# Reordering of the pair-sum placement against the last feature group in the GpSimd stream of the second layer

A Trainium2 kernel in raw Bass, reviewed for correctness before it was run.

## The reference

~~~python
import numpy as np
import jax
import jax.numpy as jnp
def _softmax(x, axis=-1):
    return jax.nn.softmax(x, axis=axis)
def _gelu(x):
    return jax.nn.gelu(x, approximate=True)
def _silu(x):
    return jax.nn.silu(x)
def _sigmoid(x):
    return jax.nn.sigmoid(x)
def _layernorm(x, axis=-1, eps=1e-05):
    m = jnp.mean(x, axis=axis, keepdims=True)
    v = jnp.var(x, axis=axis, keepdims=True)
    return (x - m) / jnp.sqrt(v + eps)
def _scatter_add(tgt, idx, src, axis=0):
    return tgt.at[idx].add(src)
def _segment_sum(src, seg, n):
    return jax.ops.segment_sum(src, seg, n)
kernel_name = 'mk_prb_d2_jaxref_r8_cd4c79'
def setup_inputs(seed: int=0):
    np.random.seed(seed)
    _w = jnp.asarray
    def _L0_attn_setup():
        import jax, jax.numpy as jnp
        import numpy as np
        B, N = (2, 256)
        H, R = (8, 64)
        IN_DIM, OUT_DIM = (64, 64)
        D = IN_DIM + OUT_DIM
        INIT = 1.0
        key = jax.random.key(seed)
        k1, k2, k3, k4 = jax.random.split(key, 4)
        x = jax.random.normal(k1, (B, N, D), dtype=jnp.float32)
        Wq = jax.random.normal(k2, (H * R, D), dtype=jnp.float32) * (INIT / np.sqrt(H * R * D))
        Wk = jax.random.normal(k3, (H * R, D), dtype=jnp.float32) * (INIT / np.sqrt(H * R * D))
        Wv = jax.random.normal(k4, (H * D, D), dtype=jnp.float32) * (INIT / np.sqrt(H * D * D))
        Wk = Wk.at[:, -1].set(0.0)
        rows = np.arange(1, H + 1) * D - 1
        Wv = Wv.at[rows, :IN_DIM].set(0.0)
        return {'x': x, 'Wq': Wq, 'Wk': Wk, 'Wv': Wv}
    _L0_attn_in = _L0_attn_setup()
    def _L0_ffn_setup():
        import jax, jax.numpy as jnp
        import numpy as np
        NUM_EXPERTS = 8
        CAPACITY = 80
        key = jax.random.key(seed)
        ks = jax.random.split(key, 5)
        D, E, F = (128, NUM_EXPERTS, 512)
        inputs = jax.random.normal(ks[0], (2, 256, D), dtype=jnp.float32)
        gate_w = jax.random.normal(ks[1], (D, E), dtype=jnp.float32) * 0.02
        gate_b = jnp.zeros((E,), dtype=jnp.float32)
        w1 = jax.random.normal(ks[2], (E, D, F), dtype=jnp.float32) * 0.02
        b1 = jnp.zeros((E, F), dtype=jnp.float32)
        w2 = jax.random.normal(ks[3], (E, F, D), dtype=jnp.float32) * 0.02
        b2 = jnp.zeros((E, D), dtype=jnp.float32)
        return {'inputs': inputs, 'gate_w': gate_w, 'gate_b': gate_b, 'w1': w1, 'b1': b1, 'w2': w2, 'b2': b2}
    _L0_ffn_in = _L0_ffn_setup()
    def _L1_attn_setup():
        import jax, jax.numpy as jnp
        import numpy as np
        EPS_RHO = 1e-08
        EPS_DEN = 1e-09
        def _rho_signed_sqrt(x):
            return jnp.sqrt(jax.nn.relu(x) + EPS_RHO) - jnp.sqrt(jax.nn.relu(-x) + EPS_RHO)
        key = jax.random.key(seed)
        ks = jax.random.split(key, 8)
        B, N, C, A = (2, 64, 128, 64)
        s_c = 1.0 / np.sqrt(C)
        s_a = 1.0 / np.sqrt(A)
        return {'X': jax.random.normal(ks[0], (B, N, C), jnp.float32), 'Wq': jax.random.normal(ks[1], (A, C), jnp.float32) * s_c, 'Wk': jax.random.normal(ks[2], (A, C), jnp.float32) * s_c, 'Wphi': jax.random.normal(ks[3], (A,), jnp.float32) * s_a, 'Wy_w': jax.random.normal(ks[4], (C, C), jnp.float32) * s_c, 'Wy_b': jax.random.normal(ks[5], (C,), jnp.float32) * s_c, 'We_w': jax.random.normal(ks[6], (C, A), jnp.float32) * s_a, 'We_b': jax.random.normal(ks[7], (C,), jnp.float32) * s_a}
    _L1_attn_in = _L1_attn_setup()
    def _L1_ffn_setup():
        import jax, jax.numpy as jnp
        import numpy as np
        B, S, H = (2, 128, 128)
        DFF = 256
        E = 8
        TOPK = 2
        def _expert_ffn(x, w1, b1, w2, b2, wg, bg, w3, b3):
            x1 = jnp.einsum('bsh,hf->bsf', x, w1) + b1
            x2 = jnp.einsum('bsh,hf->bsf', x, w2) + b2
            z = x1 * x2
            s = jax.nn.silu(jnp.einsum('bsf,fg->bsg', z, wg) + bg)
            return jnp.einsum('bsg,gh->bsh', s, w3) + b3
        key = jax.random.key(seed)
        ks = jax.random.split(key, 12)
        sc = 0.02
        return {'x': jax.random.normal(ks[0], (B, S, H), jnp.float32), 'gate_w': jax.random.normal(ks[1], (H, E), jnp.float32) * sc, 'gate_b': jnp.zeros((E,), jnp.float32), 'w1': jax.random.normal(ks[2], (E, H, DFF), jnp.float32) * sc, 'b1': jnp.zeros((E, DFF), jnp.float32), 'w2': jax.random.normal(ks[3], (E, H, DFF), jnp.float32) * sc, 'b2': jnp.zeros((E, DFF), jnp.float32), 'wg': jax.random.normal(ks[4], (E, DFF, DFF), jnp.float32) * sc, 'bg': jnp.zeros((E, DFF), jnp.float32), 'w3': jax.random.normal(ks[5], (E, DFF, H), jnp.float32) * sc, 'b3': jnp.zeros((E, H), jnp.float32)}
    _L1_ffn_in = _L1_ffn_setup()
    _d = {'L0_attn_x': _L0_attn_in['x'], 'L0_attn_Wq': _L0_attn_in['Wq'], 'L0_attn_Wk': _L0_attn_in['Wk'], 'L0_attn_Wv': _L0_attn_in['Wv'], 'L0_ffn_gate_w': _L0_ffn_in['gate_w'], 'L0_ffn_gate_b': _L0_ffn_in['gate_b'], 'L0_ffn_w1': _L0_ffn_in['w1'], 'L0_ffn_b1': _L0_ffn_in['b1'], 'L0_ffn_w2': _L0_ffn_in['w2'], 'L0_ffn_b2': _L0_ffn_in['b2'], 'L1_attn_Wq': _L1_attn_in['Wq'], 'L1_attn_Wk': _L1_attn_in['Wk'], 'L1_attn_Wphi': _L1_attn_in['Wphi'], 'L1_attn_Wy_w': _L1_attn_in['Wy_w'], 'L1_attn_Wy_b': _L1_attn_in['Wy_b'], 'L1_attn_We_w': _L1_attn_in['We_w'], 'L1_attn_We_b': _L1_attn_in['We_b'], 'L1_ffn_gate_w': _L1_ffn_in['gate_w'], 'L1_ffn_gate_b': _L1_ffn_in['gate_b'], 'L1_ffn_w1': _L1_ffn_in['w1'], 'L1_ffn_b1': _L1_ffn_in['b1'], 'L1_ffn_w2': _L1_ffn_in['w2'], 'L1_ffn_b2': _L1_ffn_in['b2'], 'L1_ffn_wg': _L1_ffn_in['wg'], 'L1_ffn_bg': _L1_ffn_in['bg'], 'L1_ffn_w3': _L1_ffn_in['w3'], 'L1_ffn_b3': _L1_ffn_in['b3']}
    _x0 = _d['L0_attn_x']
    _d['L0_attn_x'] = jax.random.normal(jax.random.fold_in(jax.random.key(seed), 1), (4, 512, 128), dtype=_x0.dtype)
    del _x0
    return _d
def reference(L0_attn_x, L0_attn_Wq, L0_attn_Wk, L0_attn_Wv, L0_ffn_gate_w, L0_ffn_gate_b, L0_ffn_w1, L0_ffn_b1, L0_ffn_w2, L0_ffn_b2, L1_attn_Wq, L1_attn_Wk, L1_attn_Wphi, L1_attn_Wy_w, L1_attn_Wy_b, L1_attn_We_w, L1_attn_We_b, L1_ffn_gate_w, L1_ffn_gate_b, L1_ffn_w1, L1_ffn_b1, L1_ffn_w2, L1_ffn_b2, L1_ffn_wg, L1_ffn_bg, L1_ffn_w3, L1_ffn_b3):
    def _L0_attn_ref(x, Wq, Wk, Wv):
        import jax, jax.numpy as jnp
        import numpy as np
        B, N = (2, 256)
        H, R = (8, 64)
        IN_DIM, OUT_DIM = (64, 64)
        D = IN_DIM + OUT_DIM
        INIT = 1.0
        b, n, d = x.shape
        Q = (x @ Wq.T).reshape(b, n, H, R)
        K = (x @ Wk.T).reshape(b, n, H, R)
        V = (x @ Wv.T).reshape(b, n, H, d)
        attn = jnp.einsum('bnhr,bmhr->bhnm', Q, K)
        attn = jax.nn.softmax(attn, axis=-1)
        out = jnp.einsum('bhnm,bmhd->bnd', attn, V)
        return out
    def _L0_ffn_ref(inputs, gate_w, gate_b, w1, b1, w2, b2):
        import jax, jax.numpy as jnp
        import numpy as np
        NUM_EXPERTS = 8
        CAPACITY = 80
        D = inputs.shape[-1]
        tokens = inputs.reshape(-1, D)
        logits = tokens @ gate_w + gate_b
        probs = jax.nn.softmax(logits, axis=-1)
        expert_idx = jnp.argmax(probs, axis=-1)
        mask1 = jax.nn.one_hot(expert_idx, NUM_EXPERTS, dtype=jnp.float32)
        pos = jnp.sum(jnp.cumsum(mask1, axis=0) * mask1, axis=-1) - 1.0
        pos = pos.astype(jnp.int32)
        keep = (pos < CAPACITY).astype(jnp.float32)
        gate_prob = jnp.sum(probs * mask1, axis=-1)
        pos_oh = jax.nn.one_hot(pos, CAPACITY, dtype=jnp.float32)
        sec_mask = mask1[:, :, None] * pos_oh[:, None, :] * keep[:, None, None]
        combine_weights = sec_mask * gate_prob[:, None, None]
        dispatch = jnp.einsum('nec,nd->ecd', sec_mask, tokens)
        h = jax.nn.gelu(jnp.einsum('ecd,edf->ecf', dispatch, w1) + b1[:, None, :])
        expert_out = jnp.einsum('ecf,efd->ecd', h, w2) + b2[:, None, :]
        out = jnp.einsum('nec,ecd->nd', combine_weights, expert_out)
        return out.reshape(inputs.shape)
    def _L1_attn_ref(X, Wq, Wk, Wphi, Wy_w, Wy_b, We_w, We_b):
        import jax, jax.numpy as jnp
        import numpy as np
        EPS_RHO = 1e-08
        EPS_DEN = 1e-09
        def _rho_signed_sqrt(x):
            return jnp.sqrt(jax.nn.relu(x) + EPS_RHO) - jnp.sqrt(jax.nn.relu(-x) + EPS_RHO)
        q = jnp.einsum('bnc,ac->bna', X, Wq)
        k = jnp.einsum('bnc,ac->bna', X, Wk)
        Vy = jnp.einsum('bnc,dc->bnd', X, Wy_w) + Wy_b
        e = jax.nn.relu(_rho_signed_sqrt(q[:, :, None, :] + k[:, None, :, :]))
        scores = jnp.einsum('bija,a->bij', e, Wphi)
        m = jnp.max(scores, axis=-1, keepdims=True)
        ex = jnp.exp(scores - m)
        denom = jnp.sum(ex, axis=-1)
        part1 = jnp.einsum('bij,bjc->bic', ex, Vy)
        Ew = jnp.einsum('bij,bija->bia', ex, e)
        part2 = jnp.einsum('bia,ca->bic', Ew, We_w) + We_b * denom[..., None]
        return (part1 + part2) / (denom[..., None] + EPS_DEN)
    def _L1_ffn_ref(x, gate_w, gate_b, w1, b1, w2, b2, wg, bg, w3, b3):
        import jax, jax.numpy as jnp
        import numpy as np
        B, S, H = (2, 128, 128)
        DFF = 256
        E = 8
        TOPK = 2
        def _expert_ffn(x, w1, b1, w2, b2, wg, bg, w3, b3):
            x1 = jnp.einsum('bsh,hf->bsf', x, w1) + b1
            x2 = jnp.einsum('bsh,hf->bsf', x, w2) + b2
            z = x1 * x2
            s = jax.nn.silu(jnp.einsum('bsf,fg->bsg', z, wg) + bg)
            return jnp.einsum('bsg,gh->bsh', s, w3) + b3
        logits = jnp.einsum('bsh,he->bse', x, gate_w) + gate_b
        topv, topi = jax.lax.top_k(logits, TOPK)
        probs = jax.nn.softmax(topv, axis=-1)
        out = jnp.zeros_like(x)
        for e in range(E):
            we = jnp.sum(probs * (topi == e), axis=-1)
            y = _expert_ffn(x, w1[e], b1[e], w2[e], b2[e], wg[e], bg[e], w3[e], b3[e])
            out = out + we[..., None] * y
        return out
    x = L0_attn_x
    xn = _layernorm(x, axis=-1)
    x = x + _L0_attn_ref(xn, L0_attn_Wq, L0_attn_Wk, L0_attn_Wv) + _L0_ffn_ref(xn, L0_ffn_gate_w, L0_ffn_gate_b, L0_ffn_w1, L0_ffn_b1, L0_ffn_w2, L0_ffn_b2)
    xn = _layernorm(x, axis=-1)
    x = x + _L1_attn_ref(xn, L1_attn_Wq, L1_attn_Wk, L1_attn_Wphi, L1_attn_Wy_w, L1_attn_Wy_b, L1_attn_We_w, L1_attn_We_b) + _L1_ffn_ref(xn, L1_ffn_gate_w, L1_ffn_gate_b, L1_ffn_w1, L1_ffn_b1, L1_ffn_w2, L1_ffn_b2, L1_ffn_wg, L1_ffn_bg, L1_ffn_w3, L1_ffn_b3)
    return x
_drawn_inputs = setup_inputs
def setup_inputs(seed=0):
    import zlib
    import numpy as np
    out = dict(_drawn_inputs(seed))
    spreads = {'L0_ffn_gate_b': (0.0, 0.798),
     'L0_ffn_b1': (0.0, 0.8),
     'L0_ffn_b2': (0.0, 0.8),
     'L1_ffn_gate_b': (0.0, 0.267),
     'L1_ffn_b1': (0.0, 0.8),
     'L1_ffn_b2': (0.0, 0.8),
     'L1_ffn_bg': (0.0, 0.8),
     'L1_ffn_b3': (0.0, 0.8)}
    factors = {'L0_attn_Wq': 8.0,
     'L0_attn_Wk': 8.0,
     'L0_attn_Wv': 8.0,
     'L0_ffn_gate_w': 5.604,
     'L0_ffn_w1': 8.0,
     'L0_ffn_w2': 8.0,
     'L1_ffn_w1': 8.0,
     'L1_ffn_w2': 8.0,
     'L1_ffn_wg': 8.0,
     'L1_ffn_w3': 5.878,
     'L1_attn_Wk': 7.741,
     'L1_attn_Wphi': 8.0,
     'L1_attn_Wy_w': 5.062,
     'L1_attn_Wy_b': 5.221,
     'L1_attn_We_b': 4.089}
    for name, (base, spread) in spreads.items():
        noise = np.random.default_rng([zlib.crc32(name.encode()), seed]).standard_normal(out[name].shape)
        drawn = base * np.exp(spread * noise) if base else spread * noise
        out[name] = jnp.asarray(drawn.astype(out[name].dtype))
    for name, factor in factors.items():
        out[name] = (out[name] * factor).astype(out[name].dtype)
    return out
~~~

## The kernel before

This version passed the check below.

Parts that the change does not touch are left out, as marked.

~~~python
from contextlib import ExitStack
import math
import concourse.bass as bass
from concourse import mybir
F32 = mybir.dt.float32
BF16 = mybir.dt.bfloat16
F16 = mybir.dt.float16
F32R = mybir.dt.float32r
U32 = mybir.dt.uint32
ALU = mybir.AluOpType
ACT = mybir.ActivationFunctionType
AX = mybir.AxisListType
P = 128
B, N, D = 4, 512, 128
TOK = B * N
NT = TOK // P
TB = N // P
H, R = 8, 64
E = 8
CAP = 80
SLOTS = E * CAP
ST = SLOTS // P
F0 = 512
FT = F0 // P
DFF = 256
GT = DFF // P
A = 64
BLK = 64
PAIRS = BLK // 2
QUADS = 4
GROUPS = PAIRS // QUADS
LN_EPS = 1e-5
EPS_RHO = 1e-8
EPS_DEN = 1e-9
DV = D + 1
EX_LIFT = 15
REGION = 16192
DROPPED = 4096
# ... lines 39 to 70 left out
def layers_kernel(nc, x, wqk, wv, gate0_w, gate0_b, w1, b1, w2, b2,
# ... lines 72 to 78 left out
    with ExitStack() as ctx:
        def sb(name, shape, dt=F32):
            return ctx.enter_context(nc.sbuf_tensor(name, shape, dt))
# ... lines 82 to 103 left out
        g.scattered = ctx.enter_context(nc.semaphore("scattered"))
        g.expert_in = ctx.enter_context(nc.semaphore("expert_in"))
        g.disp = nc.dram_tensor("disp", (SLOTS, D), F32, kind="Internal").ap()
        g.eout = nc.dram_tensor("eout", (SLOTS, D), F32, kind="Internal").ap()
        g.x_tiles = x.rearrange("b (t p) d -> p (b t) d", p=P)
        g.out_tiles = out.rearrange("b (t p) d -> p (b t) d", p=P)
        with ExitStack() as first:
            def scratch(name, shape, dt=F32):
                return first.enter_context(nc.sbuf_tensor(name, shape, dt))
# ... lines 113 to 154 left out
def normalise_and_route(nc, g):
    with ExitStack() as ctx:
        def sb(name, shape, dt=F32):
            return ctx.enter_context(nc.sbuf_tensor(name, shape, dt))
        def sem(name):
            return ctx.enter_context(nc.semaphore(name))
# ... lines 161 to 174 left out
        psX = ctx.enter_context(nc.psum_tensor("psX", [P, 4, 512], F32))
        psL = ctx.enter_context(nc.psum_tensor("psL", [P, NT, E], F32))
        psC = ctx.enter_context(nc.psum_tensor("psC", [P, 2, NT, E], F32))
# ... lines 178 to 287 left out
def first_layer(nc, g, take):
    STEPS = H * TB
    with ExitStack() as ctx:
        def sem(name):
            return ctx.enter_context(nc.semaphore(name))
        def rounded(name, *shape):
            return ctx.enter_context(nc.sbuf_tensor(name, [P] + list(shape), F32R))
# ... lines 295 to 311 left out
        ps = ctx.enter_context(nc.psum_tensor("ps0", [P, 8, 512], F32))
        SB, TBK, PJ, AV, VB = (0, 1), (2, 3), 4, 5, (6, 7)
        VALUES_AT = {1: 0, 3: 2, 5: 4, 7: 6, 10: 1, 11: 3, 13: 5, 15: 7}
        VALUES = list(VALUES_AT.values())
        QK_AT, Q_HI, K_HI, Q_LO, K_LO = 0, 1, 2, 2, 3
        STAGE_AT = H * TB - 6
        LAG_T, LAG_LO = 3, 4
        AV_AT = (8, 9, 10, 10)
# ... lines 320 to 334 left out
        ROWS_AT, GELU_AT = 17, 23
        UP_AT = {18: (0, 1), 19: (2, 3), 20: (4, 5), 21: (6, 7)}
        DOWN_AT = {25: (0, 1), 26: (2, 3), 27: (4, 5), 28: (6, 7)}
        SCATTERS_FIRST, CONSTANTS_AT, GATHERS_AT = 3, 16, 2
        OUT_AT = 7
        DRAIN = OUT_AT + 3
# ... lines 341 to 526 left out
        def _(pe):
# ... lines 528 to 635 left out
            row(B, drain=True)
def prepare_constants(pool, g, made, prep, part):
    v = g.sel[:].rearrange("p g c (h a) -> p g c h a", h=2)
    if part == 0:
        pool.memset(g.sel[:], 0.0).then_inc(made, 1)
    elif part == 1:
        pool.memset(g.mask_c, 1.0).then_inc(made, 1)
        pool.memset(g.phi_cols[:], 0.0)
        pool.memset(g.weT[:, D:DV], 0.0)
# ... lines 645 to 650 left out
    elif part < 3 + GROUPS:
        gg = part - 3
        if gg == 0:
            pool.wait_ge(made, 2)
        for half in range(2):
            if half:
# ... lines 657 to 662 left out
    elif part == 3 + GROUPS:
        pool.affine_select(out=g.mask_c, in_=g.mask_c, compare_op=ALU.is_ge, fill=0.0, base=-16,
                           pattern=[[-32, QUADS]], channel_multiplier=1).then_inc(made, 1)
    elif part == 4 + GROUPS:
        pool.wait_ge(made, 3)
        pool.affine_select(out=g.mask_c, in_=g.mask_c, compare_op=ALU.is_ge, fill=0.0, base=31,
                           pattern=[[32, QUADS]], channel_multiplier=-1).then_inc(made, 1)
def second_route(nc, g, take):
    with ExitStack() as ctx:
        def sb(name, shape, dt=F32):
            return ctx.enter_context(nc.sbuf_tensor(name, shape, dt))
        def sem(name):
            return ctx.enter_context(nc.semaphore(name))
# ... lines 676 to 681 left out
        psX = ctx.enter_context(nc.psum_tensor("psX1", [P, 4, 512], F32))
        psL = ctx.enter_context(nc.psum_tensor("psL1", [P, NT, E], F32))
        psP = ctx.enter_context(nc.psum_tensor("psP1", [P, 3, 512], F32))
# ... lines 685 to 789 left out
def second_layer(nc, g, sb):
    x1, xnT, ident = g.x1, g.xnT, g.ident
    share = g.share[:].rearrange("p t e -> p (t e)")
    MB = TOK // BLK
    BB = N // BLK
    ON_POOL = [2, 2, 2, 2, 2, 2, 2, 2]
    ON_DVE = [1, 0, 1, 1, 0, 1, 1, 0]
    ON_ACT = [QUADS - d - p for d, p in zip(ON_DVE, ON_POOL)]
    HUGE = 3.4028234663852886e38
    BANKS = 3
    with ExitStack() as ctx:
        def sem(name):
            return ctx.enter_context(nc.semaphore(name))
# ... lines 803 to 818 left out
        ps = ctx.enter_context(nc.psum_tensor("ps2", [P, 8, 512], F32))
# ... lines 820 to 826 left out
        ex_ready, exh_ready, spread_ready = sem("ex_ready"), sem("exh_ready"), sem("spread_ready")
        bc_done, reduced, placed = sem("bc_done"), sem("reduced"), sem("placed")
        exT_done, exT_kept = sem("exT_done"), sem("exT_kept")
        o_done, fin_steps, fin_ready, out_done = sem("o2_done"), sem("fin_steps"), sem("fin_ready"), sem("out_done")
# ... lines 831 to 838 left out
        FEATURE_LAG, ROOT_LAG = 1, 2
        SCORES_AT = {(6, 2): 0, (7, 0): 1, (7, 3): 2, (0, 0): 3, (0, 3): 4, (1, 2): 5, (2, 2): 6, (3, 0): 7}
        FIRST_SCORES_AT = {(1, 2): 0, (1, 3): 1, (2, 1): 2, (2, 2): 3, (3, 0): 4, (3, 1): 5, (3, 3): 6, (4, 0): 7}
        LEFT_AT, EXT_AT = (7, 1), 7
# ... lines 843 to 846 left out
        FEATURES_AHEAD = 2 * (PAIRS - sum(ON_DVE))
# ... lines 848 to 851 left out
        SPLIT_AT, SILU_AT, LIFT_AT = (7, 1), ((7, 0), (7, 2)), 6
        AHEAD_EXP = (1, 0)
        def slot_parts(m):
            return m // BB, m * PAIRS
        with nc.Block() as block:
            @block.vector
            def _(dve):
                def feature(m, j, gg, c, ahead=False):
                    if ahead or ON_POOL[gg] <= c < ON_POOL[gg] + ON_DVE[gg]:
                        b, pair0 = slot_parts(m)
                        dve.tensor_scalar(feat[:, j, QUADS * gg + c, :], kT[:, bass.ds(b * N, N)],
# ... lines 863 to 887 left out
                    else:
                        dve.scalar_tensor_tensor(row, psO[:, 0:D], den[:], row, ALU.mult, ALU.add).then_inc(fin_ready, 1)
                def product(m, f, first=False):
                    dve.wait_ge(right_done, m * GT + f + 1)
                    dve.wait_ge(left_kept, m * GT + f + 1)
                    if not first:
                        dve.wait_ge(gate_done, m * GT)
                    dve.scalar_tensor_tensor(z[:, f, :], psX, b2[:, f, bass.ds(m % E, 1)], left[:, f, :],
                                             ALU.add, ALU.mult).then_inc(z_ready, 1)
                def silu(m, f):
                    dve.wait_ge(lifted, m * GT + f + 1)
                    dve.scalar_tensor_tensor(s[:, f, :], (psZ, psX)[f], bg[:, f, bass.ds(m % E, 1)], s[:, f, :],
                                             ALU.add, ALU.mult).then_inc(s_ready, 1)
                def add_experts(m, i, first=False):
                    if i == 0:
                        if not first:
                            dve.wait_ge(y_added, m * TB)
                        dve.wait_ge(y_done, m + 1)
                        dve.wait_ge(fin_ready, m + 1)
                    row = x1[:, bass.ds(m // E * TB + i, 1), :].rearrange("p t d -> p (t d)")
                    dve.scalar_tensor_tensor(row, psY[:, i * D:(i + 1) * D],
                                             share[:, bass.ds(m // E * (TB * E) + i * E + m % E, 1)], row,
                                             ALU.mult, ALU.add).then_inc(y_added, 1)
                def split(m, j, before=2):
                    dve.wait_ge(exh_ready, m + 1)
                    if before == 2:
                        dve.wait_ge(bc_done, (m - 1) * PAIRS)
                    dve.scalar_tensor_tensor(spread[:, j, :], exh[:], g.split_by[:], ex[:, j, :],
                                             ALU.mult, ALU.add).then_inc(spread_ready, 1)
                def tile(t, first=False, last=False):
                    for j in range(2):
                        m = t * 2 + j
                        none, final = first and j == 0, last and j == 1
                        work = {
                            (1, 2): lambda: product(m, 0, none),
                            (3, 0): lambda: product(m, 1, none),
                            (2, 0): lambda: none or finish(m - 1, 0),
                            (2, 1): lambda: none or finish(m - 1, 1),
                            (2, 2): lambda: none or finish(m - 1, 2),
                            (4, 0): lambda: none or add_experts(m - 1, 0, first),
                            (4, 1): lambda: final or largest(m + 1, 1 - j),
                            (5, 0): lambda: none or add_experts(m - 1, 1),
                            (5, 2): lambda: none or add_experts(m - 1, 2),
                            (5, 3): lambda: none or add_experts(m - 1, 3),
                            SILU_AT[0]: lambda: silu(m, 0),
                            SILU_AT[1]: lambda: silu(m, 1),
                            SPLIT_AT: lambda: final or split(m + 1, 1 - j, before=1 if none else 2),
                        }
                        for gg in range(GROUPS):
                            late = behind(m, j, gg, FEATURE_LAG)
                            for c in range(QUADS):
                                reduce_pair(m, j, gg, c)
                                if (gg, c) in work:
                                    work[gg, c]()
                                if makes(late, first, last):
                                    if c == 0:
                                        dve.wait_ge(reduced, (late[0] - 2) * PAIRS + QUADS * (late[2] + 1))
                                    feature(*late[0:3], c)
                for n in range(2 * GROUPS):
                    for c in range(QUADS):
                        feature(n // GROUPS, n // GROUPS, n % GROUPS, c, ahead=True)
                    if n == GROUPS - 1:
                        dve.wait_ge(shareT_done, 1)
                        for c in range(B):
                            dve.tensor_copy(shareT[c], b3_banks[c][0:E, :]).then_inc(shareT_kept, 1)
                        dve.tensor_scalar(share, share, 0.5, None, ALU.mult).then_inc(halved, 1)
                        dve.tensor_scalar(bgh[:], bg[:], 0.5, None, ALU.mult).then_inc(bg_halved, 1)
                    if n == GROUPS + AHEAD_EXP[0]:
                        largest(0, 0)
                    if n == GROUPS + AHEAD_EXP[0] + 1:
                        for c in range(B):
                            dve.wait_ge(b3_done, c + 1)
                            xr = x1[:, c * TB:(c + 1) * TB, :]
                            dve.tensor_tensor(xr, xr, b3_banks[c].rearrange("p (t d) -> p t d", t=TB),
                                              ALU.add).then_inc(b3_added, 1)
                dve.wait_ge(halved, 1)
                dve.wait_ge(b3_added, B)
                split(0, 0, before=0)
                tile(0, first=True)
                with dve.Fori(1, NT - 1) as t:
                    tile(t)
                tile(NT - 1, last=True)
                for part in range(3):
                    finish(MB - 1, part)
                for i in range(TB):
                    add_experts(MB - 1, i)
            @block.scalar
            def _(act):
                def features(m, j, gg):
                    b, pair0 = slot_parts(m)
                    act.wait_ge(reduced, m * PAIRS - 2 * PAIRS + QUADS * (gg + 1))
                    act.sem_inc(act_passed, 1)
                    for c in range(ON_DVE[gg] + ON_POOL[gg], QUADS):
                        act.activation(feat[:, j, QUADS * gg + c, :], kT[:, bass.ds(b * N, N)], ACT.Relu,
                                       bias=q2[:, bass.ds(pair0 + GROUPS * c + gg, 1)]).then_inc(act_feat, 1)
                def roots(m, j, gg, ahead=False):
                    if ahead:
                        act.wait_ge(feat_ready, m * PAIRS + QUADS * (gg + 1))
                    else:
                        act.wait_ge(feat_ready, m * sum(ON_DVE) + FEATURES_AHEAD + sum(ON_DVE[:gg + 1]))
                        act.wait_ge(act_feat, (m - 2) * sum(ON_ACT) + sum(ON_ACT[:gg + 1]))
                        act.wait_ge(pool_feat, (m - 2) * sum(ON_POOL) + sum(ON_POOL[:gg + 1]))
                    grp = feat[:, j, QUADS * (gg - 1):QUADS * (gg + 1), :].rearrange("p k n -> p (k n)")
                    act.activation(grp, grp, ACT.Sqrt, bias=eps[:]).then_inc(e_ready, 2)
                def exponentials(m, j, before=2):
                    act.wait_ge(shift_ready, m + 1)
                    if before == 2:
                        act.wait_ge(exT_done, m - 1)
                        act.wait_ge(spread_ready, m - 1)
                    act.activation(ex[:, j, :], psS, ACT.Exp, bias=shift[:, j:j + 1]).then_inc(ex_ready, 1)
                    if before:
                        act.wait_ge(spread_ready, m)
                    act.activation(exh[:], psS, ACT.Exp, bias=shift[:, j:j + 1]).then_inc(exh_ready, 1)
                def keep_exT(m, j, warm=True):
                    act.wait_ge(exT_done, m + 1)
                    if warm:
                        act.wait_ge(o_done, m - 1)
                    act.activation(exT[:, j, :, j * BLK:(j + 1) * BLK].rearrange("p t (c r) -> p t c r", c=QUADS),
                                   psT.rearrange("p (t c r) -> p t c r", t=TB, c=QUADS)[:, :, :, 0:16],
                                   ACT.Copy).then_inc(exT_kept, 1)
                def keep_left(m, f, first=False):
                    act.wait_ge(left_done, m * GT + f + 1)
                    if not first:
                        act.wait_ge(z_ready, m * GT - GT + f + 1)
                    act.sem_inc(act_passed, 1)
                    act.activation(left[:, f, :], psY, ACT.Identity, bias=b1[:, f, bass.ds(m % E, 1)]).then_inc(left_kept, 1)
                def tanh_half(m, first=False):
                    if not first:
                        act.wait_ge(y_done, m)
                    for f in range(GT):
                        act.wait_ge(gate_done, m * GT + f + 1)
                        act.sem_inc(act_passed, 1)
                        act.activation(s[:, f, :], (psZ, psX)[f], ACT.Tanh, bias=bgh[:, f, bass.ds(m % E, 1)],
                                       scale=0.5).then_inc(tanh_ready, 1)
                def tile(t, first=False, last=False):
                    for j in range(2):
                        m = t * 2 + j
                        none = first and j == 0
                        for gg in range(GROUPS):
                            if gg == LEFT_AT[0] and not (last and j == 1):
                                keep_left(m + 1, 0)
                            if gg == LEFT_AT[1] and not none:
                                keep_left(m, 1)
                            if gg == EXT_AT:
                                keep_exT(m, j, warm=not first)
                            if gg == 5 and not (last and j == 1):
                                exponentials(m + 1, 1 - j, before=1 if none else 2)
                            if gg == 5:
                                tanh_half(m, none)
                            late = behind(m, j, gg, ROOT_LAG)
                            if late[2] % 2 and makes(late, first, last):
                                roots(*late[0:3])
                            late = behind(m, j, gg, FEATURE_LAG)
                            if makes(late, first, last):
                                features(*late[0:3])
                act.wait_ge(bg_halved, 1)
                for n in range(2 * GROUPS):
                    if n % 2:
                        roots(n // GROUPS, n // GROUPS, n % GROUPS, ahead=True)
                    if n == GROUPS + AHEAD_EXP[1]:
                        exponentials(0, 0, before=0)
                        keep_left(0, 0, first=True)
                    if n == GROUPS + AHEAD_EXP[1] + 5:
                        keep_left(0, 1, first=True)
                tile(0, first=True)
                with act.Fori(1, NT - 1) as t:
                    tile(t)
                tile(NT - 1, last=True)
            @block.gpsimd
            def _(pool):
                def place(m):
                    j = m % 2
                    pool.wait_ge(reduced, (m + 1) * PAIRS)
                    if m > 1:
                        pool.wait_ge(o_done, m - 1)
                    v = sumsT[:, j, j * BLK:(j + 1) * BLK].rearrange("p (c g h) -> p g c h", c=QUADS, h=2)
                    for h in range(2):
                        if m or h:
                            pool.wait_ge(placed, 2 * m + h)
                        pool.wait_ge(lifted, (m + 1) * GT)
                        made = min(m * sum(ON_POOL) + sum(ON_POOL[:-1]), (MB - 2) * sum(ON_POOL))
                        pool.wait_ge(pool_feat, made)
                        pool.tensor_copy(v[h * A:(h + 1) * A, :, :, h], sums[h * A:(h + 1) * A, j]).then_inc(placed, 1)
                def lift(m):
                    if m:
                        pool.wait_ge(placed, 2 * m)
                    for f in range(GT):
                        pool.wait_ge(tanh_ready, m * GT + f + 1)
                        pool.tensor_scalar(s[:, f, :], s[:, f, :], 1.0, 1.0, ALU.mult, ALU.add).then_inc(lifted, 1)
                def features(m, gg):
                    b, j = m // BB, m % 2
                    before = (m - 2) * sum(ON_POOL) + sum(ON_POOL[:gg])
                    mine = range(ON_POOL[gg])
                    if before == 0 or (m % BB == 0 and gg == 0):
                        if b > 1:
                            pool.wait_ge(pool_cut, before - BB * sum(ON_POOL))
                        pool.tensor_scalar(negq[:, b % 2, :], q2[:, b * N // 2:(b + 1) * N // 2], -1.0, None,
                                           ALU.mult).then_inc(negq_ready, 1)
                        pool.wait_ge(negq_ready, b + 1)
                    if gg == GROUPS - 1:
                        pool.wait_ge(placed, 2 * (m - 1))
                    for c in mine:
                        pool.wait_ge(reduced, (m - 2) * PAIRS + QUADS * gg + c + 1)
                        at = m * PAIRS + GROUPS * c + gg
                        pool.tensor_scalar(feat[:, j, QUADS * gg + c, :], kT[:, b * N:(b + 1) * N], HUGE, negq[:, b % 2, at - b * N // 2:at - b * N // 2 + 1],
                                           ALU.min, ALU.max).then_inc(pool_cut, 1)
                    for n, c in enumerate(mine):
                        at = m * PAIRS + GROUPS * c + gg
                        f = feat[:, j, QUADS * gg + c, :]
                        pool.wait_ge(pool_cut, before + n + 1)
                        pool.tensor_scalar(f, f, 1.0, q2[:, at:at + 1], ALU.mult, ALU.add).then_inc(pool_feat, 1)
                for m in range(MB):
                    for gg in range(GROUPS):
                        if gg == LIFT_AT:
                            lift(m)
                        if gg == GROUPS - 1 and m + 2 < MB:
                            place(m)
                        if m + 2 < MB:
                            features(m + 2, gg)
                    if m + 2 >= MB:
                        place(m)
            @block.tensor
            def _(pe):
                def scores(m, j, gg, first=False):
                    pe.wait_ge(e_ready, m * GROUPS + gg + 1)
                    if gg == 0 and not first:
                        pe.wait_ge(exh_ready, m)
                    for c in range(QUADS):
                        ins = pe.matmul(psS[32 * c:32 * (c + 1), :], phi_cols[:, gg, :],
                                        feat[:, j, QUADS * gg + c, :], start=(gg == 0), stop=(gg == GROUPS - 1))
                    if gg == GROUPS - 1:
                        ins.then_inc(s_done, 1)
                def broadcast(m, j, gg, c, warm=True):
                    k = QUADS * gg + c
                    if warm or k >= BANKS:
                        before = k - BANKS if k >= BANKS else k + PAIRS // BANKS * BANKS - PAIRS
                        before = before - BANKS if before >= 0 and k < BANKS else before
                        pe.wait_ge(reduced, m * PAIRS + before + 1)
                    pe.matmul(psB[:, k % BANKS, :], sel[:, gg, c, :], spread[:, j, :], start=True,
                              stop=True).then_inc(bc_done, 1)
                def transpose_ex(m, j, first=False):
                    pe.wait_ge(ex_ready, m + 1)
                    if not first:
                        pe.wait_ge(fin_ready, m)
                    for i in range(TB):
                        ins = pe.transpose(psT[:, i * P:(i + 1) * P], ex[:, j, i * P:(i + 1) * P], ident[:])
                    ins.then_inc(exT_done, 1)
                def combine(m, j, half):
                    b = m // BB
                    if half == 0:
                        pe.wait_ge(placed, 2 * (m + 1))
                        pe.wait_ge(exT_kept, m + 1)
                    for i in (2 * half, 2 * half + 1):
                        pe.matmul(psO[:, 0:DV], exT[:, j, i, :],
                                  V[:, bass.ds(b * TB + i, 1), :].rearrange("p t d -> p (t d)"),
                                  start=(i == 0), stop=False)
                    if half:
                        pe.matmul(psO[:, 0:DV], sumsT[:, j, :], weT[:], start=False, stop=True).then_inc(o_done, 1)
                def left_product(m, f, first=0):
                    if f == 0:
                        pe.wait_ge(w12_in, (m + 1) * 32)
                        if first < 2:
                            pe.wait_ge(left_kept, m * GT)
                        if first < 1:
                            pe.wait_ge(y_added, (m - 1) * TB)
                    else:
                        pe.wait_ge(left_kept, m * GT + 1)
                    pe.matmul(psY, w1[:, f * P:(f + 1) * P], xnT[:, bass.ds(m // E * N, N)], start=True,
                              stop=True).then_inc(left_done, 1)
                def right_product(m, f, first=0):
                    if f:
                        pe.wait_ge(z_ready, m * GT + 1)
                    elif first < 2:
                        pe.wait_ge(s_ready, m * GT)
                    pe.matmul(psX, w2[:, f * P:(f + 1) * P], xnT[:, bass.ds(m // E * N, N)], start=True,
                              stop=True).then_inc(right_done, 1)
                def gate(m, f, half):
                    if half == 0 and f == 0:
                        pe.wait_ge(z_ready, (m + 1) * GT)
                        pe.wait_ge(wg_in, (m + 1) * 16)
                    ins = pe.matmul((psZ, psX)[f], wg[:, half * DFF + f * P:half * DFF + (f + 1) * P], z[:, half, :],
                                    start=(half == 0), stop=(half == 1))
                    if half:
                        ins.then_inc(gate_done, 1)
                def down(m, half, last=False):
                    if half == 0:
                        pe.wait_ge(s_ready, (m + 1) * GT)
                        pe.wait_ge(w3_in, (m + 1) * 16)
                        if not last:
                            pe.wait_ge(left_kept, (m + 2) * GT)
                    for i in (2 * half, 2 * half + 1):
                        for f in range(GT):
                            ins = pe.matmul(psY[:, i * D:(i + 1) * D], s[:, f, i * P:(i + 1) * P],
                                            w3[:, f * D:(f + 1) * D], start=(f == 0), stop=(f == GT - 1))
                    if half:
                        ins.then_inc(y_done, 1)
                def tile(t, first=False, last=False):
                    for j in range(2):
                        m = t * 2 + j
                        none, final = first and j == 0, last and j == 1
                        work = {
                            (0, 3): lambda: left_product(m, 1),
                            (1, 1): lambda: none or combine(m - 1, 1 - j, 0),
                            (1, 3): lambda: none or combine(m - 1, 1 - j, 1),
                            (2, 1): lambda: right_product(m, 1),
                            (2, 3): lambda: none or down(m - 1, 0),
                            (3, 1): lambda: none or down(m - 1, 1),
                            (3, 3): lambda: gate(m, 0, 0),
                            (4, 1): lambda: gate(m, 0, 1),
                            (4, 3): lambda: gate(m, 1, 0),
                            (5, 1): lambda: gate(m, 1, 1),
                            (6, 1): lambda: transpose_ex(m, j, none),
                            (6, 3): lambda: final or left_product(m + 1, 0, first=1 if none else 0),
                            (0, 2): lambda: none or right_product(m, 0),
                        }
                        pe.wait_ge(spread_ready, m + 1)
                        for gg in range(GROUPS):
                            for c in range(QUADS):
                                broadcast(m, j, gg, c, warm=not none)
                                if (gg, c) in work:
                                    work[gg, c]()
                                if none and (gg, c) in FIRST_SCORES_AT:
                                    scores(1, 1, FIRST_SCORES_AT[gg, c])
                                if (gg, c) in SCORES_AT and not (none and gg < 6):
                                    k = SCORES_AT[gg, c]
                                    if gg >= 6 and not last:
                                        scores(m + 2, j, k)
                                    elif gg < 6 and not final:
                                        scores(m + 1, 1 - j, k)
                for t in range(NT):
                    ins = pe.transpose(b3_banks[t // TB][0:E, (t % TB) * P:(t % TB + 1) * P],
                                       share[:, t * E:(t + 1) * E], ident[:])
                ins.then_inc(shareT_done, 1)
                for gg in range(GROUPS):
                    if gg == GROUPS - 2:
                        for t in range(NT):
                            pe.wait_ge(shareT_kept, t // TB + 1)
                            ins = pe.matmul(b3_banks[t // TB][:, (t % TB) * P:(t % TB + 1) * P],
                                            shareT[t // TB][:, (t % TB) * P:(t % TB + 1) * P], g.b3[:],
                                            start=True, stop=True)
                            if t % TB == TB - 1:
                                ins.then_inc(b3_done, 1)
                    scores(0, 0, gg, first=True)
                pe.wait_ge(b3_added, B)
                left_product(0, 0, first=2)
                right_product(0, 0, first=2)
                tile(0, first=True)
                with pe.Fori(1, NT - 1) as t:
                    tile(t)
                tile(NT - 1, last=True)
                down(MB - 1, 0, last=True)
                down(MB - 1, 1)
                combine(MB - 1, 1, 0)
                combine(MB - 1, 1, 1)
            @block.sync
            def _(sp):
                def load_up(e):
                    sp.dma_start(w1[:], g.e_w1[bass.ds(e, 1), :, :].rearrange("e d f -> (e d) f")).then_inc(w12_in, 16)
                    sp.dma_start(w2[:], g.e_w2[bass.ds(e, 1), :, :].rearrange("e d f -> (e d) f")).then_inc(w12_in, 16)
                def load_gate(e):
                    sp.dma_start(wg[:].rearrange("p (t n) -> p t n", t=GT),
                                 g.e_wg[bass.ds(e, 1), :, :].rearrange("e (t p) n -> p (e t) n", p=P)).then_inc(wg_in, 16)
                def load_down(e):
                    sp.dma_start(w3[:].rearrange("p (t n) -> p t n", t=GT),
                                 g.e_w3[bass.ds(e, 1), :, :].rearrange("e (t p) n -> p (e t) n", p=P)).then_inc(w3_in, 16)
                load_up(0)
                load_gate(0)
                load_down(0)
                with sp.Fori(1, MB) as u:
                    sp.wait_ge(right_done, u * GT)
                    load_up(u % E)
                    sp.wait_ge(gate_done, u * GT)
                    load_gate(u % E)
                    sp.wait_ge(y_done, u)
                    load_down(u % E)
                for b in range(B):
                    sp.wait_ge(fin_ready, (b + 1) * BB)
                    sp.wait_ge(y_added, (b + 1) * BB * TB)
                    sp.dma_start(g.out_tiles[:, b * TB:(b + 1) * TB, :], x1[:, b * TB:(b + 1) * TB, :]).then_inc(out_done, 16)
                sp.wait_ge(out_done, 16 * B)
def _layout(inputs):
    import numpy as np
    def heads(w, width):
        return np.asarray(w).reshape(8, width, 128).transpose(2, 0, 1)
    def columns(b):
        b = np.asarray(b)
        return b.reshape(b.shape[0], -1, 128).transpose(2, 1, 0)
    def twice(w):
        return np.concatenate([w, w], axis=1)
    i = {k: np.asarray(v) for k, v in inputs.items()}
    return {
        "x": i["L0_attn_x"],
        "wqk": np.concatenate([heads(i["L0_attn_Wq"], 64), heads(i["L0_attn_Wk"], 64)], axis=2),
        "wv": i["L0_attn_Wv"].T,
        "gate0_w": i["L0_ffn_gate_w"], "gate0_b": i["L0_ffn_gate_b"],
        "w1": i["L0_ffn_w1"], "b1": columns(i["L0_ffn_b1"]).transpose(0, 2, 1), "w2": i["L0_ffn_w2"], "b2": i["L0_ffn_b2"],
        "a_wq": twice(i["L1_attn_Wq"].T), "a_wk": twice(i["L1_attn_Wk"].T),
        "a_phi": np.concatenate([i["L1_attn_Wphi"], i["L1_attn_Wphi"]]).reshape(128, 1),
        "a_wy": i["L1_attn_Wy_w"].T, "a_wyb": i["L1_attn_Wy_b"],
        "a_we": np.concatenate([i["L1_attn_We_w"].T, i["L1_attn_We_w"].T], axis=0), "a_web": i["L1_attn_We_b"],
        "gate1_w": i["L1_ffn_gate_w"], "gate1_b": i["L1_ffn_gate_b"],
# ... lines 1289 to 1293 left out
def kernel(**inputs):
# ... lines 1295 to 1299 left out
    for name, a in _layout(inputs).items():
        a = np.ascontiguousarray(a)
        arrays[f"in_{name}"] = a
        args[name] = nc.dram_tensor(f"in_{name}", a.shape, mybir.dt.from_np(a.dtype), kind="ExternalInput").ap()
    out = nc.dram_tensor("out_0", (B, N, D), F32, kind="ExternalOutput").ap()
# ... lines 1305 to 1308 left out
~~~

## The change

In each slot the GpSimd stream now makes all eight feature groups of slot m + 2 before it copies slot m's pair sums into `sumsT`. The last feature group therefore no longer queues behind the end of the reduction and the copy, and ScalarE's last square-root step can start sooner. The waits around the copy move with it: the copy waits for every feature of slot m + 2, and the first feature group of the next slot waits for the copy. The special case for the last two slots disappears, since the copy now always closes the slot.

~~~diff
--- before.py
+++ after.py
@@ -1064,9 +1064,9 @@
                     for h in range(2):
                         if m or h:
                             pool.wait_ge(placed, 2 * m + h)
                         pool.wait_ge(lifted, (m + 1) * GT)
-                        made = min(m * sum(ON_POOL) + sum(ON_POOL[:-1]), (MB - 2) * sum(ON_POOL))
+                        made = min(m + 1, MB - 2) * sum(ON_POOL)
                         pool.wait_ge(pool_feat, made)
                         pool.tensor_copy(v[h * A:(h + 1) * A, :, :, h], sums[h * A:(h + 1) * A, j]).then_inc(placed, 1)
                 def lift(m):
                     if m:
@@ -1077,16 +1077,16 @@
                 def features(m, gg):
                     b, j = m // BB, m % 2
                     before = (m - 2) * sum(ON_POOL) + sum(ON_POOL[:gg])
                     mine = range(ON_POOL[gg])
+                    if gg == 0 and m > 2:
+                        pool.wait_ge(placed, 2 * (m - 2))
                     if before == 0 or (m % BB == 0 and gg == 0):
                         if b > 1:
                             pool.wait_ge(pool_cut, before - BB * sum(ON_POOL))
                         pool.tensor_scalar(negq[:, b % 2, :], q2[:, b * N // 2:(b + 1) * N // 2], -1.0, None,
                                            ALU.mult).then_inc(negq_ready, 1)
                         pool.wait_ge(negq_ready, b + 1)
-                    if gg == GROUPS - 1:
-                        pool.wait_ge(placed, 2 * (m - 1))
                     for c in mine:
                         pool.wait_ge(reduced, (m - 2) * PAIRS + QUADS * gg + c + 1)
                         at = m * PAIRS + GROUPS * c + gg
                         pool.tensor_scalar(feat[:, j, QUADS * gg + c, :], kT[:, b * N:(b + 1) * N], HUGE, negq[:, b % 2, at - b * N // 2:at - b * N // 2 + 1],
@@ -1099,14 +1099,11 @@
                 for m in range(MB):
                     for gg in range(GROUPS):
                         if gg == LIFT_AT:
                             lift(m)
-                        if gg == GROUPS - 1 and m + 2 < MB:
-                            place(m)
                         if m + 2 < MB:
                             features(m + 2, gg)
-                    if m + 2 >= MB:
-                        place(m)
+                    place(m)
             @block.tensor
             def _(pe):
                 def scores(m, j, gg, first=False):
                     pe.wait_ge(e_ready, m * GROUPS + gg + 1)
~~~

## The check

The check is the build for the chip, then a run in the instruction-level simulator with its race detector on. The run must end, and the outputs must be finite and agree with the reference within bounds. The ways it can end:

A. it passes
B. a data race: two accesses to the same memory (SBUF, PSUM or DRAM) that nothing orders, a PSUM bank conflict among them
C. a semaphore race: a wait that different increments can meet, or an increment or clear that is not ordered with a wait and can change what the wait sees
D. deadlock or hang: instructions wait on each other for ever, whether the build finds the cycle, the simulator stops, or the run times out
E. NaN or inf turns up in an output or on the way
F. wrong values: finite, but they differ from the reference by more than the check allows
G. a read of memory that was never written or still holds another tile's data, or an access out of bounds
H. the build refuses the kernel: no space, an operand or instruction that the hardware rules do not allow, or a check of the builder such as low-precision accumulation
I. the chip stops the program with an error

## The review, before the run

Constants: MB = 32, BB = 8, GROUPS = 8, PAIRS = 32, GT = 2, and `sum(ON_POOL)` = 16. The GpSimd stream is a plain Python loop, so every wait value can be counted. In trip m it now runs features(m+2, 0..5), lift(m), features(m+2, 6..7), place(m).

**Reuse of `sums`, the riskiest point.** place(m) reads `sums[..., j]`, and reduce_pair(m+2) should write the same half.
- Before the change, one chain ordered the two through features(m+2, 7). It waited for `placed` ≥ 2(m+1), its `pool_feat` released roots(m+2, 7), and then scores, exponentials, split, broadcast and the reduction followed. The change removes this chain.
- A second chain remains. In slot m+1 at (1, 1), PE runs combine(m), which has `pe.wait_ge(placed, 2 * (m + 1))`. PE issues broadcast(m+2, 0, 0) only after that, in slot m+2.
- reduce_pair's body is not shown. It consumes the broadcast in `psB`, whose bank PE reuses on `reduced`, so it must wait for that `bc_done`.
- The copy is therefore finished before the first overwrite. The value 2(m+1) covers both halves, since the h = 1 copy waits for the h = 0 increment.

**Reuse of `sumsT`.** place(m) still has `pool.wait_ge(o_done, m - 1)`, so combine(m-2) has finished reading that half. Unchanged.

**`feat` for group 7, now written earlier.** Each write follows `pool.wait_ge(reduced, (m - 2) * PAIRS + QUADS * gg + c + 1)`, so the old entry's reduction is done. The scores of the old slot precede its broadcasts, so PE's reads are covered too. Groups 0 to 6 already relied on exactly this.

**Count of `pool_feat`.** After features(m+2, 7) there are 16(m+1) increments for m ≤ 29, and 480 after that. `made = min(m + 1, MB - 2) * sum(ON_POOL)` gives 16, 32, …, 480, 480, 480. It is met exactly and never exceeds what has been issued.

**Count of `placed`.** features(m', 0) waits for 2(m'-2). It runs in trip m'-2, after place(m'-3) has brought the count to 2(m'-2). At m' = 2 there is no earlier copy and the wait is skipped. In trips 30 and 31, which have no features, lift's wait of 2m separates it from the preceding copy. The increments are serialised by `pool.wait_ge(placed, 2 * m + h)`, so no wait can be met by the wrong one.

**GpSimd against itself.** The Trainium skill's GPSIMD Engine Reference says consecutive Pool instructions are not a barrier between the Q7 cores. The copies use half the partitions, so completion fences matter here. place(m) still waits for `lifted` ≥ 2(m+1) and for all earlier features. The next Pool work after it, the `negq` refresh included, sits behind the new `placed` wait. Both sides stay fenced.

**Deadlock.** features(m+2, 7) needs at most `reduced` ≥ 32m + 30 and its own `pool_cut`, neither of which needs place(m). place(m) needs `reduced` ≥ 32(m+1), `lifted` and an older `o_done`, and slot m produces these without place(m). combine(m) waits in slot m+1, after the whole reduction of slot m is in PE's program. features(m+3, 0) already needed `reduced` ≥ 32(m+1) + 1, so queueing behind place(m) closes no cycle.

**ScalarE.** roots(m+2, 7) no longer implies that place(m) is done, but ScalarE touches neither `sums` nor `sumsT`. tanh_half(m+1) is ordered after lift(m) through `y_done`, `s_ready` and `lifted`, independently of `placed`.

**Other.** Operands, shapes, dtypes, PSUM banks and arithmetic are unchanged, and `negq` keeps its `pool_cut` and `negq_ready` waits.

Least trust: the `sums` reuse, because the argument given for it rests on PE's combine wait together with a reduce_pair body that is out of view.

Chances: A 91%, B 4%, C 1.5%, D 2%, E 0.3%, F 0.6%, G 0.3%, H 0.2%, I 0.1%.

Forecast: A

## The result

The version passed the check. It also gave the right result on a Trainium2 chip.

## An earlier try

An earlier version of this change failed with a data race:

~~~text
RaceCondition: Serialization hazard (Pool instruction with Q7 core 0 reading SBUF partitions 64-79 then Pool instruction with Q7 core 4 reading SBUF partitions 64-79): the earlier instruction is Pool instruction #420 and engine Pool is only synchronized with Pool instructions through #419 when the current instruction issues; two Q7 cores both reading, or both writing, the same 16 SBUF partitions at the same time can corrupt data and hang the Pool engine (seen on trn2 hardware). Make the Pool engine wait for the earlier instruction's completion before it issues the current one.
Earlier instruction:
I-6712 :  PL TensorCopy wait:S[pool_feat]>=96 out=[dt.float32@sumsT_set+16577:[[256, 64], [2, 8], [16, 4]]] in=[dt.float32@sums_set+4128:[[64, 64], [1, 32]]]  update:S[placed]++1
Current instruction:
I-6713 :  PL TensorScalarPtr out=[dt.float32@negq_set+256:[[512, 128], [1, 256]]] in=[dt.float32@q2_set+256:[[1024, 128], [1, 256]], -1] op0=AluOpType.mult reverse0=False op1=AluOpType.bypass reverse1=False apply_transpose=False is_tensor_scalar_addr=False is_scalar_tensor_tensor=False is_tensor_tensor_scan=False negate_second_output=False  update:S[negq_ready]++1
~~~

From that version to this one:

~~~diff
--- before.py
+++ after.py
@@ -1072,26 +1072,26 @@
                     if m:
                         pool.wait_ge(placed, 2 * m)
                     for f in range(GT):
                         pool.wait_ge(tanh_ready, m * GT + f + 1)
                         pool.tensor_scalar(s[:, f, :], s[:, f, :], 1.0, 1.0, ALU.mult, ALU.add).then_inc(lifted, 1)
                 def features(m, gg):
                     b, j = m // BB, m % 2
                     before = (m - 2) * sum(ON_POOL) + sum(ON_POOL[:gg])
                     mine = range(ON_POOL[gg])
+                    if gg == 0 and m > 2:
+                        pool.wait_ge(placed, 2 * (m - 2))
                     if before == 0 or (m % BB == 0 and gg == 0):
                         if b > 1:
                             pool.wait_ge(pool_cut, before - BB * sum(ON_POOL))
                         pool.tensor_scalar(negq[:, b % 2, :], q2[:, b * N // 2:(b + 1) * N // 2], -1.0, None,
                                            ALU.mult).then_inc(negq_ready, 1)
                         pool.wait_ge(negq_ready, b + 1)
-                    if gg == 0 and m > 2:
-                        pool.wait_ge(placed, 2 * (m - 2))
                     for c in mine:
                         pool.wait_ge(reduced, (m - 2) * PAIRS + QUADS * gg + c + 1)
                         at = m * PAIRS + GROUPS * c + gg
                         pool.tensor_scalar(feat[:, j, QUADS * gg + c, :], kT[:, b * N:(b + 1) * N], HUGE, negq[:, b % 2, at - b * N // 2:at - b * N // 2 + 1],
                                            ALU.min, ALU.max).then_inc(pool_cut, 1)
                     for n, c in enumerate(mine):
                         at = m * PAIRS + GROUPS * c + gg
                         f = feat[:, j, QUADS * gg + c, :]
                         pool.wait_ge(pool_cut, before + n + 1)
~~~

## Which parts matter

Each of these was run through the same check:

- the change without its part at lines 1068 to 1068 (from `made = min(m * sum(ON_POOL) + sum(ON_POOL[:-1]), (MB - 2) * sum(ON_POO`) of the kernel before: passed the check
- the change without its part at lines 1081 to 1081 (from `if before == 0 or (m % BB == 0 and gg == 0):`) of the kernel before: failed with a data race ("RaceCondition: Serialization hazard (Pool instruction with Q7 core 0 reading SBUF partitions 64-79 then Pool instruction with Q7 core 4 reading SBUF partitions 64-79): the earlier instruction is Pool instruction #240 and engine Pool is only synchronized with Pool instructions through #239 when the current instruction issues; two Q7 cores both reading, or both writing, the same 16 SBUF partitions at the same time can corrupt data and hang the Pool engine (seen on trn2 hardware). Make the Pool engine wait for the earlier instruction's completion before it ")
- the change without its part at lines 1087 to 1088 (from `if gg == GROUPS - 1:`) of the kernel before: deadlocked ("DeadlockException: Deadlock detected! / simulate(): machine quiescent with 6 timeline(s) still parked — deadlock: /   core 0 I-4629: parked on SemWait { wait: SyncWait { sync_type: semaphore, id: 185, ant_name: Some("bc_done"), wait_mode: sem_ge_imm, wait_value: Some(39), wait_reg: None }, receive_overhead_ns: 7 }")

## Why

The change moves `place(m)` behind `features(m+2, 7)`. Three things must hold: GpSimd must stay fenced against itself, no wait may need a later instruction of the same stream, and `sums` must not be overwritten early.

**GpSimd against itself.** The second copy of each `place` works on partitions 64 to 127 only. In the tool message, core 0 reads partitions 64-79 for that copy, while core 4 reads them for the next instruction, which spans 128 partitions. The two instructions read unrelated buffers (`sums` and `q2`), and the pair is still refused.

The copy must therefore complete before the next full-width instruction issues. The line is `pool.wait_ge(placed, 2 * (m - 2))` under `if gg == 0 and m > 2:`, placed ahead of the `negq` refresh.

The earlier try had this wait below the refresh. Its failing copy waits for `pool_feat` ≥ 96, and `made` gives 96 = 6 · 16 for m = 5, so it is `place(5)`. The next Pool work is `features(8, 0)`. Since 8 % `BB` is 0, it begins with the `negq` refresh, with b = 1. The offset 256 in the message agrees. The refresh also stands ahead of the wait for m = 16 and 24 in that try. In the other slots after the first, the refresh is skipped and the wait came first in either version.

With the wait left out altogether, the failure moves to Pool instruction #240. Each trip from 1 to 5 issues 32 feature instructions, 2 for `lift` and 2 copies, 36 in all. 420 − 5 · 36 = 240, which is the second copy of `place(0)`. By the order of the code, the next Pool instruction is an ordinary feature of `features(3, 0)`, with no refresh involved. In trips 30 and 31, which make no features, `pool.wait_ge(placed, 2 * m)` in `lift` is the fence.

**The removed wait.** In trip 0 of the new code, `features(2, 7)` stands first and `place(0)` after it. The old line `pool.wait_ge(placed, 2 * (m - 1))` would make the earlier instruction wait for `placed` ≥ 2, which only the later `place(0)` can give. The run that kept the line deadlocked.

The parked value fits. PE issues 32 broadcasts in slot 0 and six in slot 1 up to (1, 1), 38 in total. Then `combine(0, ...)` waits for `placed` ≥ 2, and an instruction waits for `bc_done` ≥ 39. No visible wait on `bc_done` can take that value, so it most likely belongs to the unprinted `reduce_pair`.

**Reuse of `sums`.** The same run fits the chain: without `place(0)`, `combine(0)` holds PE inside slot 1. The broadcasts of slot m+2 come later in PE's order than `combine(m)`, so, if `reduce_pair` waits for its broadcast, the overwrite of that half cannot begin before the copy is done. The full version passed the race detector.

**The value of `made`.** For m up to 29 the old formula gives 16m + 14, two short of the features issued before the copy; for the last two slots both formulas give 480. The run with it passed, so the new value is not needed for this check. A likely reason is that the first copy starts at partition 0 and keeps the core mapping of full-width instructions, while the second copy waits for the first through `pool.wait_ge(placed, 2 * m + h)`. No run isolates this.

Not settled: whether the detector would catch a broken `sums` chain (not run), and whether the new order is faster, since no timing is shown.

## On a chip

The version also gave the right result on a Trainium2 chip, but that does not show how the variants with a part left out would behave there; they are not run on a chip as far as shown. The tool message says the core overlap can corrupt data and hang the Pool engine and was seen on trn2 hardware. The Trainium skill's GPSIMD Engine Reference adds that a core starts its share of the next Pool instruction without waiting for the others, so one clean run is no proof that a fence can be dropped.

## The review in hindsight

The forecast was right. The deciding step was "The next Pool work after it, the `negq` refresh included, sits behind the new `placed` wait." The earlier try differs from this version in exactly that, and it failed.

The deadlock section was sound for the version under review: it checked that `features(m+2, 7)` needs nothing from `place(m)`. The run that kept the old wait shows what happens when it does.

The review gave least trust to the `sums` reuse and inferred that the unprinted `reduce_pair` waits for `bc_done`. The parked wait for 39 supports this.

One real flaw is small. The rule it cited concerns a read of data that another core wrote. The refused pair reads two unrelated buffers in the same partitions, a broader condition. The review's remark that "The copies use half the partitions" pointed there but did not say that two reads suffice. It also did not ask whether the exact value of `made` matters; the run with the old formula passed.

## What to carry to other kernels

When a GpSimd instruction on part of the partitions is moved, find the first Pool instruction after it on every path, guarded ones included, that reads (or writes) with a different core any of the partitions that the moved one also reads (or writes), as a full-width one may, and check that a completion wait or an explicit drain stands ahead of it. Check the Pool instructions before the moved one in the same way. Two reads of unrelated buffers are enough for the detector to refuse the pair if different cores serve the same partitions and no completion wait or explicit drain stands between them. When a producer moves later in its own stream, search that stream for waits on its semaphore that now stand before it: a wait for a count that only the moved producer can bring deadlocks there.
